# A change to a kernel

A Trainium2 kernel in raw Bass. Each change is traced through the code before it is run; then its result is given, and at the end why.

## The inputs

The reference program's inputs, by name, type and shape:

~~~text
x: float32 [2, 2048, 640]
ctx_2048: float32 [2, 77, 1024]
fside_Bx4x4_0: float32 [2, 4, 4]
L0_xattn_w_q: float32 [640, 640]
L0_xattn_w_k: float32 [1024, 640]
L0_xattn_w_v: float32 [1024, 640]
L0_xattn_w_k_ip: float32 [1024, 640]
L0_xattn_w_v_ip: float32 [1024, 640]
L0_xattn_w_out: float32 [640, 640]
L0_xattn_b_out: float32 [640]
~~~

## The kernel

This version passes the check below.

~~~python
from contextlib import ExitStack
import concourse.bass as bass
from concourse import mybir
F32 = mybir.dt.float32
F32R = mybir.dt.float32r
ALU = mybir.AluOpType
ACT = mybir.ActivationFunctionType
AX_X = mybir.AxisListType.X
P = 128
BATCH, SEQ, D, C = 2, 2048, 640, 1024
HEADS, DH = 20, 32
DUMMY, IP = 4, 4
TOKENS = 77
TEXT = TOKENS - DUMMY - IP
IMG = DUMMY + IP
IMG_PAD = 32
CTX_COLS = 2 * TEXT + IMG_PAD
BOXES = 4
GRID_W, GRID_H = 64, 32
NEG = -10000.0
SCALE = float(DH) ** -0.5
KD = D // P
KC = C // P
SQ = 32
KEYS = 96
KB = KEYS // SQ
QB = P // SQ
HG = P // DH
GW = HG * TOKENS
W = 512
QT = W // P
TILES = SEQ // W
UNITS = BATCH * TILES * KD
AHEAD_Q, AHEAD_S = 2, 1
LATE = KD
K_SLOTS, V_SLOTS, AHEAD_K = 2, 3, 2
V_SLOT, V_ROUND = (0, 1, 2, 0, 2), (0, 0, 0, 1, 1)
V_OLD = {3: 0, 4: 2}
V_OLD_STEP = {2: 3, 3: 4}
X_JOBS = {0: (0, 1, 2), 1: (3, 4)}
FIRST_X_STEPS = (1, 2)
WO_JOBS = {4: (0,), 5: (1,), 6: (2,), 7: (3,), 8: (4,)}
BEHIND_OUT = KD + 1
def xattn_kernel(nc, x, ctx, bbox, grid, eye, w_q, w_k, w_v, w_k_ip, w_v_ip, w_out, b_out, out):
    es = ExitStack()
    at = {}
    LINE, ROW = 64, W * 4
    top = [-(-nc.sbuf_base // ROW) * ROW]
    def sb(name, shape, dt=F32):
        at[name] = top[0]
        n = 4
        for s in shape[1:]:
            n *= s
        top[0] += -(-n // LINE) * LINE
        assert top[0] <= nc.sbuf_usable_end, (name, top[0], nc.sbuf_usable_end)
        return nc.alloc_sbuf_tensor_at(name, shape, dt, offset=at[name])
    def over(name, owner, shape, offset=0):
        return nc.alloc_sbuf_tensor_at(name, shape, F32, offset=at[owner] + offset)
    def sem(name):
        return es.enter_context(nc.semaphore(name))
    with es:
        x_hi = sb("x_hi", [P, BATCH, KD, W], F32R)
        x_lo = sb("x_lo", [P, BATCH, KD, W], F32R)
        o_hi = sb("o_hi", [P, BATCH, KD, W], F32R)
        o_lo = sb("o_lo", [P, BATCH, KD, W], F32R)
        prob_k = sb("prob_k", [P, 2, QB, QT * HG, SQ])
        prob = sb("prob", [P, 2, QT * HG, KEYS])
        prob_t = sb("prob_t", [P, 2, KB, QT * HG, SQ])
        q = sb("q", [P, 2, W])
        assert top[0] % ROW == 0
        wq_hi = sb("wq_hi", [P, KD, D], F32R)
        wq_lo = sb("wq_lo", [P, KD, D], F32R)
        wo_hi = sb("wo_hi", [P, KD, D], F32R)
        wo_lo = sb("wo_lo", [P, KD, D], F32R)
        stage = sb("stage", [P, KD, D])
        v = sb("v", [P, BATCH, D])
        k = sb("k", [P, BATCH, KD, TOKENS])
        eye_sb = sb("eye_sb", [P, P + BATCH * IMG])
        ident = eye_sb[:, 0:P]
        fold = eye_sb[:, P:P + BATCH * IMG].rearrange("p (b n) -> p b n", b=BATCH)
        vt = sb("vt", [P, BATCH, TOKENS])
        mask = sb("mask", [P, BATCH, TILES, QT, IMG])
        bias = sb("bias", [P, KD])
        box = sb("box", [P, BATCH, BOXES, 4])
        grid_sb = sb("grid_sb", [P, 1 + TILES * QT])
        text_max = sb("text_max", [P, 2, QT, HG])
        img_max = sb("img_max", [P, 2, QT, HG])
        den = sb("den", [P, 2, 2, QT * HG])
        rden = sb("rden", [P, 2, 2, QT * HG])
        scratch = sb("scratch", [P, BATCH * TILES * QT * (2 * BOXES + 1) + 2 * BATCH * BOXES])
        img_part = sb("img_part", [P, 2, P])
        res = sb("res", [P, 2, W])
        half = KD * W * 4
        x0_raw = over("x0_raw", "o_lo", [P, KD, W])
        wk_raw = over("wk_raw", "o_hi", [P, K_SLOTS, KC, P], half)
        wki_raw = over("wki_raw", "o_lo", [P, K_SLOTS, KC, P], half)
        wv_raw = over("wv_raw", "wo_hi", [P, V_SLOTS, KC, P])
        wvi_raw = over("wvi_raw", "wo_lo", [P, V_SLOTS, KC, P])
        ctx_sb = over("ctx_sb", "res", [P, KC, CTX_COLS])
        assert at["res"] + KC * CTX_COLS * 4 <= nc.sbuf_usable_end
        ps = es.enter_context(nc.psum_tensor("ps", [P, 8, 512], F32))
        Q_BANK, OUT_BANK, O_BANK = 4, 5, 7
        LAST_BANKS = [6, 0, 1, 2, 3]
        WARM_BANK, WARM = 3, 11
        V_BANK, PART_COL = 6, 256
        K_BANKS = [5, 6, 5, 5, 5]
        K_PART_BANKS = [6, 6, 5, 5, 5]
        k_places = [ps[:, bank, 0:BATCH * TOKENS].rearrange("p (b n) -> p b n", b=BATCH) for bank in K_BANKS]
        v_place = ps[:, V_BANK, 0:BATCH * TOKENS].rearrange("p (b n) -> p b n", b=BATCH)
        v_turned = ps[0:TOKENS, V_BANK, 0:BATCH * P].rearrange("p (b n) -> p b n", b=BATCH)
        stage_loaded = [sem(f"stage_loaded{k}") for k in range(KD)]
        stage_hi = sem("stage_hi")
        stage_lo = sem("stage_lo")
        x0_loaded = [sem(f"x0_loaded{k}") for k in range(KD)]
        x0_hi = sem("x0_hi")
        x0_lo = sem("x0_lo")
        grid_loaded = sem("grid_loaded")
        eye_loaded = sem("eye_loaded")
        bias_loaded = sem("bias_loaded")
        ctx_loaded = sem("ctx_loaded")
        wk_loaded = [sem(f"wk_loaded{s}") for s in range(K_SLOTS)]
        wk0_loaded = [sem(f"wk0_loaded{h}") for h in range(2)]
        wki_loaded = [sem(f"wki_loaded{s}") for s in range(K_SLOTS)]
        wv_loaded = [sem(f"wv_loaded{s}") for s in range(V_SLOTS)]
        wvi_loaded = [sem(f"wvi_loaded{s}") for s in range(V_SLOTS)]
        k_part_made = sem("k_part_made")
        k_part_copied = sem("k_part_copied")
        v_part_made = sem("v_part_made")
        v_part_copied = sem("v_part_copied")
        zeros_set = sem("zeros_set")
        mask_step = sem("mask_step")
        kt_made = sem("kt_made")
        k_copied = sem("k_copied")
        vt_made = sem("vt_made")
        vt_copied = sem("vt_copied")
        v_made = sem("v_made")
        v_copied = sem("v_copied")
        q_made = sem("q_made")
        q_copied = sem("q_copied")
        scores_made = sem("scores_made")
        scores_used = sem("scores_used")
        text_max_done = sem("text_max_done")
        img_max_done = sem("img_max_done")
        shifted = sem("shifted")
        exp_done = sem("exp_done")
        sums_done = sem("sums_done")
        rden_done = sem("rden_done")
        prob_done = sem("prob_done")
        turned = sem("turned")
        moved = [sem(f"moved{k}") for k in range(2)]
        o_made = sem("o_made")
        o_hi_done = sem("o_hi_done")
        o_lo_done = sem("o_lo_done")
        out_made = sem("out_made")
        res_loaded = [sem(f"res_loaded{k}") for k in range(2)]
        late_loaded = [sem(f"late_loaded{k}") for k in range(LATE)]
        finished = sem("finished")
        stored = [sem(f"stored{k}") for k in range(2)]
        def place(c):
            return (c // KD) % BATCH, c // (BATCH * KD), c % KD
        def turns(prologue, step, epilogue):
            prologue()
            for c in range(UNITS):
                step(c)
            epilogue()
        def exists(c):
            return 0 <= c < UNITS
        def is_early(c):
            return c < KD
        def is_late(c):
            return c >= UNITS - LATE
        def moves(c):
            return 16 * QB * KB * (c // 2 + 1)
        def q_bank(c):
            return O_BANK if c == 1 else Q_BANK
        def out_bank(c):
            return Q_BANK if c == UNITS - BEHIND_OUT - 1 else OUT_BANK
        def out_tile(c):
            if is_late(c):
                k = c - (UNITS - LATE)
                return stage[:, k, 0:W], late_loaded[k], 16
            return res[:, c % 2, :], res_loaded[c % 2], 16 * (c // 2 + 1)
        def step_jobs(c):
            if c in WO_JOBS:
                jobs = [("w_out", g) for g in WO_JOBS[c]]
            else:
                jobs = []
            first = c - c % KD + KD
            return [("x", first + k) for k in X_JOBS.get(c % KD, ()) if exists(first + k)] + jobs
        JOBS = [("w_q", g) for g in range(KD)] + [j for c in range(UNITS) for j in step_jobs(c)]
        NUMBER = {job: n for n, job in enumerate(JOBS)}
        block = es.enter_context(nc.Block())
        @block.sync
        def _(sp):
            def load(job):
                what, n = job
                src, width = {"w_q": (w_q, D), "w_out": (w_out, D), "x": (x, W)}[what]
                number = NUMBER[job]
                if number >= KD:
                    sp.wait_ge(stage_lo, number - KD + 1)
                sp.dma_start(stage[:, number % KD, 0:width], src[n]).then_inc(stage_loaded[number % KD], 16)
            def load_k(g, dst, src, loaded):
                if g >= K_SLOTS:
                    sp.wait_ge(kt_made, g - K_SLOTS + 1)
                sp.dma_start(dst[:, g % K_SLOTS, :, :], src[g]).then_inc(loaded[g % K_SLOTS], 16)
            def load_v(g, dst, src, loaded):
                if g in V_OLD:
                    sp.wait_ge(vt_made, V_OLD[g] + 1)
                sp.dma_start(dst[:, V_SLOT[g], :, :], src[g]).then_inc(loaded[V_SLOT[g]], 16)
            def move(c, kb):
                sp.wait_ge(turned, c + 1)
                if c >= 2:
                    sp.wait_ge(o_made, c - 1)
                for a in range(QB):
                    sp.dma_start(prob_k[SQ * kb:SQ * kb + SQ, c % 2, a, :, :],
                                 prob_t[SQ * a:SQ * a + SQ, c % 2, kb, :, :]).then_inc(moved[c % 2], 16)
            def residual(c):
                tile, loaded, _ = out_tile(c)
                if c < 2:
                    sp.wait_ge(vt_made, KD)
                elif is_late(c):
                    sp.wait_ge(stage_lo, len(JOBS))
                else:
                    sp.wait_ge(stored[c % 2], 16 * (c // 2))
                sp.dma_start(tile, x[c]).then_inc(loaded, 16)
            def store(c):
                sp.wait_ge(finished, c + 1)
                sp.dma_start(out[c], out_tile(c)[0]).then_inc(stored[c % 2], 16)
            def prologue():
                load(("w_q", 0))
                for kt in range(KD):
                    sp.dma_start(x0_raw[:, kt, :], x[kt]).then_inc(x0_loaded[kt], 16)
                load(("w_q", 1))
                sp.dma_start(ctx_sb[:, :, :], ctx).then_inc(ctx_loaded, 16)
                load_k(0, wki_raw, w_k_ip, wki_loaded)
                for half in range(2):
                    kts = slice(KC // 2 * half, KC // 2 * half + KC // 2)
                    sp.dma_start(wk_raw[:, 0, kts, :], w_k[0].rearrange("p (k n) -> p k n", n=P)[:, kts, :]).then_inc(wk0_loaded[half], 16)
                sp.dma_start(grid_sb[:, :], grid).then_inc(grid_loaded, 16)
                sp.dma_start(box[:, :, :, :], bbox).then_inc(grid_loaded, 16)
                sp.dma_start(eye_sb[:, :], eye).then_inc(eye_loaded, 16)
                load_k(1, wk_raw, w_k, wk_loaded)
                load_k(1, wki_raw, w_k_ip, wki_loaded)
                load(("w_q", 2))
                load_v(0, wv_raw, w_v, wv_loaded)
                load_k(2, wk_raw, w_k, wk_loaded)
                load_k(2, wki_raw, w_k_ip, wki_loaded)
                load(("w_q", 3))
                load_v(0, wvi_raw, w_v_ip, wvi_loaded)
                load(("w_q", 4))
                load_k(3, wk_raw, w_k, wk_loaded)
                load_k(3, wki_raw, w_k_ip, wki_loaded)
                load_k(4, wk_raw, w_k, wk_loaded)
                load_k(4, wki_raw, w_k_ip, wki_loaded)
                load_v(1, wv_raw, w_v, wv_loaded)
                load_v(1, wvi_raw, w_v_ip, wvi_loaded)
            def step(c):
                if exists(c - BEHIND_OUT - 1):
                    store(c - BEHIND_OUT - 1)
                for job in step_jobs(c):
                    load(job)
                if c == 1:
                    load_v(2, wv_raw, w_v, wv_loaded)
                    load_v(2, wvi_raw, w_v_ip, wvi_loaded)
                    sp.dma_start(bias[:, :], b_out).then_inc(bias_loaded, 16)
                if c in V_OLD_STEP:
                    load_v(V_OLD_STEP[c], wv_raw, w_v, wv_loaded)
                    load_v(V_OLD_STEP[c], wvi_raw, w_v_ip, wvi_loaded)
                if exists(c - BEHIND_OUT + 1):
                    residual(c - BEHIND_OUT + 1)
                for kb in range(2):
                    move(c, kb)
            def epilogue():
                for c in range(UNITS - LATE, UNITS):
                    residual(c)
                for c in range(UNITS - BEHIND_OUT - 1, UNITS):
                    store(c)
                    if c + 2 < UNITS - LATE:
                        residual(c + 2)
                for k in range(2):
                    sp.wait_ge(stored[k], 16 * (UNITS // 2))
            turns(prologue, step, epilogue)
        @block.gpsimd
        def _(pool):
            def low(job):
                what, n = job
                slot = stage[:, NUMBER[job] % KD, :]
                pool.wait_ge(stage_hi, NUMBER[job] + 1)
                if what == "x":
                    b, _, kt = place(n)
                    nc.gpsimd.tensor_tensor(x_lo[:, b, kt, :], slot[:, 0:W], x_hi[:, b, kt, :].bitcast(F32),
                                            ALU.subtract).then_inc(stage_lo, 1)
                else:
                    hi, lo = {"w_q": (wq_hi, wq_lo), "w_out": (wo_hi, wo_lo)}[what]
                    nc.gpsimd.tensor_tensor(lo[:, n, :], slot, hi[:, n, :].bitcast(F32), ALU.subtract).then_inc(stage_lo, 1)
            def prologue():
                pool.wait_ge(stage_lo, 2)
                low(("w_q", 2))
            def step(c):
                par = c % 2
                pool.wait_ge(rden_done, c + 1)
                e = prob[:, par, :, :]
                nc.gpsimd.tensor_tensor(e[:, :, 0:TEXT], e[:, :, 0:TEXT],
                                        rden[:, par, 0, :].unsqueeze(2).to_broadcast([P, QT * HG, TEXT]), ALU.mult)
                nc.gpsimd.tensor_tensor(e[:, :, TEXT:TOKENS], e[:, :, TEXT:TOKENS],
                                        rden[:, par, 1, :].unsqueeze(2).to_broadcast([P, QT * HG, IMG]),
                                        ALU.mult).then_inc(prob_done, 1)
                if c < 2:
                    low(("w_q", 3 + c))
                if c - 1 in FIRST_X_STEPS:
                    for job in step_jobs(c - 2):
                        low(job)
                elif c > max(FIRST_X_STEPS):
                    for job in step_jobs(c - 1):
                        low(job)
            turns(prologue, step, lambda: None)
        @block.scalar
        def _(act):
            def high(job):
                what, n = job
                number = NUMBER[job]
                slot = stage[:, number % KD, :]
                act.wait_ge(stage_loaded[number % KD], 16 * (number // KD + 1))
                if what == "x":
                    b, _, kt = place(n)
                    if n >= 2 * KD:
                        act.wait_ge(q_made, (n // KD - 1) * KD)
                    nc.scalar.activation(x_hi[:, b, kt, :], slot[:, 0:W], ACT.Copy).then_inc(stage_hi, 1)
                else:
                    hi = {"w_q": wq_hi, "w_out": wo_hi}[what]
                    nc.scalar.activation(hi[:, n, :], slot, ACT.Copy).then_inc(stage_hi, 1)
            def copy_q(c):
                act.wait_ge(q_made, c + 1)
                if c >= 2:
                    act.wait_ge(scores_made, c - 1)
                nc.scalar.activation(q[:, c % 2, :], ps[:, q_bank(c), :], ACT.Copy, scale=SCALE).then_inc(q_copied, 1)
            def exp(c):
                act.wait_ge(shifted, c + 1)
                nc.scalar.activation(prob[:, c % 2, :, 0:TOKENS], prob[:, c % 2, :, 0:TOKENS], ACT.Exp).then_inc(exp_done, 1)
            def move_rest(c):
                act.wait_ge(turned, c + 1)
                if c >= 2:
                    act.wait_ge(o_made, c - 1)
                for a in range(QB):
                    act.dma_start(prob_k[2 * SQ:2 * SQ + SQ // 2, c % 2, a, :, :],
                                  prob_t[SQ * a:SQ * a + SQ // 2, c % 2, 2, :, :]).then_inc(moved[c % 2], 16)
            def copy_k_part(g):
                act.wait_ge(k_part_made, g + 1)
                nc.scalar.activation(img_part[:, 0, :], ps[:, K_PART_BANKS[g], PART_COL:PART_COL + P], ACT.Copy).then_inc(k_part_copied, 1)
            def copy_v_part(g):
                act.wait_ge(v_part_made, g + 1)
                nc.scalar.activation(img_part[:, 1, :], ps[:, V_BANK, PART_COL:PART_COL + P], ACT.Copy).then_inc(v_part_copied, 1)
            def copy_k(g):
                act.wait_ge(kt_made, g + 1)
                nc.scalar.activation(k[:, :, g, :], k_places[g], ACT.Copy).then_inc(k_copied, 1)
            def copy_vt(g):
                act.wait_ge(vt_made, g + 1)
                if g > 0:
                    act.wait_ge(v_made, g)
                nc.scalar.activation(vt[:, :, :], v_place, ACT.Copy).then_inc(vt_copied, 1)
            def copy_v(g):
                act.wait_ge(v_made, g + 1)
                nc.scalar.activation(v[0:TOKENS, :, P * g:P * g + P], v_turned, ACT.Copy).then_inc(v_copied, 1)
            def o_high(c):
                b, t, g = place(c)
                act.wait_ge(o_made, c + 1)
                if c >= 2 * KD:
                    act.wait_ge(out_made, (c // KD - 1) * KD)
                nc.scalar.activation(o_hi[:, b, g, :], ps[:, O_BANK, :], ACT.Copy).then_inc(o_hi_done, 1)
            def prologue():
                high(("w_q", 0))
                for kt in range(KD):
                    act.wait_ge(x0_loaded[kt], 16)
                    nc.scalar.activation(x_hi[:, 0, kt, :], x0_raw[:, kt, :], ACT.Copy).then_inc(x0_hi, 1)
                high(("w_q", 1))
                copy_q(0)
                copy_k_part(0)
                copy_k(0)
                copy_q(1)
                high(("w_q", 2))
                copy_k_part(1)
                exp(0)
                copy_k(1)
                copy_k_part(2)
                high(("w_q", 3))
            def step(c):
                if c <= KD:
                    if c + AHEAD_K < KD:
                        copy_k(c + AHEAD_K)
                    if c > 0:
                        copy_v_part(c - 1)
                    if c > 2:
                        o_high(c - 2)
                    if c > 0:
                        copy_vt(c - 1)
                        copy_v(c - 1)
                    if c == 0:
                        copy_q(c + AHEAD_Q)
                    exp(c + AHEAD_S)
                    if c > 0:
                        copy_q(c + AHEAD_Q)
                    if c == 2:
                        o_high(c - 2)
                    if c in FIRST_X_STEPS:
                        for job in step_jobs(c - 1):
                            high(job)
                    if c + AHEAD_K + 1 < KD:
                        copy_k_part(c + AHEAD_K + 1)
                else:
                    o_high(c - 2)
                    if exists(c + AHEAD_S):
                        exp(c + AHEAD_S)
                    if exists(c + AHEAD_Q):
                        copy_q(c + AHEAD_Q)
                if c == 0:
                    high(("w_q", 4))
                move_rest(c)
                if c > max(FIRST_X_STEPS):
                    for job in step_jobs(c):
                        high(job)
            def epilogue():
                for c in range(UNITS - 2, UNITS):
                    o_high(c)
            turns(prologue, step, epilogue)
        @block.vector
        def _(dve):
            def shift_text(c):
                b, t, g = place(c)
                par = c % 2
                s = ps[:, 0:HG, 0:GW].rearrange("p h (q k) -> p q h k", k=TOKENS)
                e = prob[:, par, :, :].rearrange("p (q h) k -> p q h k", h=HG)
                dve.wait_ge(scores_made, c + 1)
                nc.vector.tensor_reduce(text_max[:, par, :, :], s[:, :, :, 0:TEXT], AX_X, ALU.max).then_inc(text_max_done, 1)
                if c >= 2:
                    dve.wait_ge(turned, c - 1)
                nc.vector.tensor_tensor(e[:, :, :, TEXT:TOKENS], s[:, :, :, TEXT:TOKENS],
                                        mask[:, b, t, :, :].unsqueeze(2).to_broadcast([P, QT, HG, IMG]), ALU.add)
                dve.wait_ge(text_max_done, c + 1)
                nc.vector.tensor_tensor(e[:, :, :, 0:TEXT], s[:, :, :, 0:TEXT],
                                        text_max[:, par, :, :].unsqueeze(3).to_broadcast([P, QT, HG, TEXT]),
                                        ALU.subtract).then_inc(scores_used, 1)
            def shift_img(c):
                par = c % 2
                e = prob[:, par, :, TEXT:TOKENS]
                m = img_max[:, par, :, :].rearrange("p q h -> p (q h)")
                dve.wait_ge(scores_used, c + 1)
                nc.vector.tensor_reduce(m, e, AX_X, ALU.max).then_inc(img_max_done, 1)
                dve.wait_ge(img_max_done, c + 1)
                nc.vector.tensor_tensor(e, e, m.unsqueeze(2).to_broadcast([P, QT * HG, IMG]),
                                        ALU.subtract).then_inc(shifted, 1)
            def sums(c):
                par = c % 2
                e = prob[:, par, :, :]
                dve.wait_ge(exp_done, c + 1)
                nc.vector.tensor_reduce(den[:, par, 0, :], e[:, :, 0:TEXT], AX_X, ALU.add)
                nc.vector.tensor_reduce(den[:, par, 1, :], e[:, :, TEXT:TOKENS], AX_X, ALU.add).then_inc(sums_done, 1)
                dve.wait_ge(sums_done, c + 1)
                if c >= 2:
                    dve.wait_ge(prob_done, c - 1)
                nc.vector.reciprocal(rden[:, par, :, :], den[:, par, :, :]).then_inc(rden_done, 1)
            def turn(c):
                dve.wait_ge(prob_done, c + 1)
                if c >= 2:
                    dve.wait_ge(moved[c % 2], moves(c - 2))
                nc.vector.transpose(prob_t[:, c % 2, :, :, :].rearrange("p k n r -> p n k r"),
                                    prob[:, c % 2, :, :].rearrange("p n (k r) -> p n k r", r=SQ)).then_inc(turned, 1)
            def o_low(c):
                b, t, g = place(c)
                dve.wait_ge(o_hi_done, c + 1)
                nc.vector.tensor_tensor(o_lo[:, b, g, :], ps[:, O_BANK, :], o_hi[:, b, g, :].bitcast(F32),
                                        ALU.subtract).then_inc(o_lo_done, 1)
            def finish(c, bank=None):
                tile, loaded, n = out_tile(c)
                dve.wait_ge(out_made, c + 1)
                dve.wait_ge(loaded, n)
                if c == 0:
                    dve.wait_ge(bias_loaded, 16)
                if bank is None:
                    bank = out_bank(c)
                nc.vector.scalar_tensor_tensor(out=tile, in0=ps[:, bank, :],
                                               scalar=bias[:, c % KD:c % KD + 1], in1=tile,
                                               op0=ALU.add, op1=ALU.add).then_inc(finished, 1)
            def masks():
                steps = [0]
                def then(ins):
                    steps[0] += 1
                    ins.then_inc(mask_step, 1)
                    dve.wait_ge(mask_step, steps[0])
                blocks = [P, BATCH, TILES * QT, BOXES]
                gx = grid_sb[:, 0:1]
                gy = grid_sb[:, 1:].unsqueeze(1).unsqueeze(3).to_broadcast(blocks)
                cells = BATCH * TILES * QT
                inside = scratch[:, 0:cells * BOXES].rearrange("p (b t m) -> p b t m", b=BATCH, m=BOXES)
                test = scratch[:, cells * BOXES:2 * cells * BOXES].rearrange("p (b t m) -> p b t m", b=BATCH, m=BOXES)
                any_in = scratch[:, 2 * cells * BOXES:2 * cells * BOXES + cells].rearrange("p (b t) -> p b t", b=BATCH)
                in_x = scratch[:, 2 * cells * BOXES + cells:].rearrange("p (s b m) -> p s b m", s=2, b=BATCH)
                edge = [box[:, :, :, k] for k in range(4)]
                m = mask[:, :, :, :, :].rearrange("p b t q k -> p b (t q) k")
                dve.wait_ge(grid_loaded, 32)
                nc.vector.tensor_scalar(in_x[:, 0], edge[0], gx, None, ALU.is_le)
                nc.vector.tensor_scalar(in_x[:, 1], edge[2], gx, None, ALU.is_ge)
                nc.vector.tensor_tensor(inside, gy, edge[1].unsqueeze(2).to_broadcast(blocks), ALU.is_ge)
                then(nc.vector.tensor_tensor(test, gy, edge[3].unsqueeze(2).to_broadcast(blocks), ALU.is_le))
                nc.vector.tensor_tensor(in_x[:, 0], in_x[:, 0], in_x[:, 1], ALU.mult)
                then(nc.vector.tensor_tensor(inside, inside, test, ALU.mult))
                then(nc.vector.tensor_tensor(inside, inside, in_x[:, 0].unsqueeze(2).to_broadcast(blocks), ALU.mult))
                nc.vector.tensor_scalar(m[:, :, :, DUMMY:IMG], inside, -NEG, NEG, ALU.mult, ALU.add)
                then(nc.vector.tensor_reduce(any_in, inside, AX_X, ALU.max))
                then(nc.vector.tensor_scalar(m[:, :, :, 0:DUMMY], any_in.unsqueeze(3).to_broadcast([P, BATCH, TILES * QT, DUMMY]),
                                             NEG, None, ALU.mult))
            def w_q_low(g):
                dve.wait_ge(stage_hi, g + 1)
                nc.vector.tensor_tensor(wq_lo[:, g, :], stage[:, g, :], wq_hi[:, g, :].bitcast(F32),
                                        ALU.subtract).then_inc(stage_lo, 1)
            def prologue():
                nc.vector.memset(q[:, 0, 0:P], 0.0).then_inc(zeros_set, 1)
                nc.vector.memset(prob[:, :, :, TOKENS:KEYS], 0.0)
                w_q_low(0)
                for kt in range(KD):
                    dve.wait_ge(x0_hi, kt + 1)
                    nc.vector.tensor_tensor(x_lo[:, 0, kt, :], x0_raw[:, kt, :], x_hi[:, 0, kt, :].bitcast(F32),
                                            ALU.subtract).then_inc(x0_lo, 1)
                w_q_low(1)
                masks()
                shift_text(0)
                shift_img(0)
                sums(0)
            def step(c):
                if exists(c + AHEAD_S):
                    shift_text(c + AHEAD_S)
                    shift_img(c + AHEAD_S)
                if c > 2:
                    o_low(c - 2)
                turn(c)
                if exists(c + AHEAD_S):
                    sums(c + AHEAD_S)
                if c == 2:
                    o_low(c - 2)
                if exists(c - BEHIND_OUT):
                    finish(c - BEHIND_OUT)
            def epilogue():
                finish(UNITS - BEHIND_OUT)
                for c in range(UNITS - 2, UNITS):
                    o_low(c)
                for c in range(UNITS - KD, UNITS):
                    finish(c, LAST_BANKS[c % KD])
            turns(prologue, step, epilogue)
        @block.tensor
        def _(pe):
            whole = range(3 * KD)
            def product(bank, w_hi, w_lo, m_hi, m_lo, b, g, n, by_kind=True):
                kind, kt = divmod(n, KD) if by_kind else (n % 3, n // 3)
                w, m = ((w_hi, m_hi), (w_lo, m_hi), (w_hi, m_lo))[kind]
                return nc.tensor.matmul(ps[:, bank, :], w[:, g, P * kt:P * kt + P], m[:, b, kt, :],
                                        start=(n == 0), stop=(n == 3 * KD - 1))
            def make_q(c, part):
                b, t, g = place(c)
                for n in part:
                    if n == 0:
                        if c >= 2:
                            pe.wait_ge(q_copied, c)
                        if c < KD:
                            pe.wait_ge(stage_hi, NUMBER[("w_q", c)] + 1)
                        elif g == 0:
                            pe.wait_ge(stage_hi, NUMBER[("x", c + KD - 1)] + 1)
                    if c == 0 and n % 3 == 0:
                        pe.wait_ge(x0_hi, n // 3 + 1)
                    if c >= KD and g == 0 and n == 2 * KD:
                        pe.wait_ge(stage_lo, NUMBER[("x", c + KD - 1)] + 1)
                    if c < KD and n == (1 if c == 0 else KD):
                        pe.wait_ge(stage_lo, NUMBER[("w_q", c)] + 1)
                    if c == 0 and n % 3 == 2:
                        pe.wait_ge(x0_lo, n // 3 + 1)
                    last = product(q_bank(c), wq_hi, wq_lo, x_hi, x_lo, b, g, n, c > 0)
                    if n == 3 * KD - 1:
                        last.then_inc(q_made, 1)
            def make_scores(c):
                b, t, g = place(c)
                pe.wait_ge(q_copied, c + 1)
                if c < KD:
                    pe.wait_ge(k_copied, c + 1)
                if c >= 1:
                    pe.wait_ge(scores_used, c)
                for n in range(QT):
                    for j in range(HG):
                        rows = slice(DH * j, DH * j + DH)
                        for half in range(2):
                            at = P // 2 * half
                            last = nc.tensor.matmul(ps[at:at + P // 2, j, TOKENS * n:TOKENS * n + TOKENS],
                                                    q[rows, c % 2, P * n + at:P * n + at + P // 2],
                                                    k[rows, b, g, :], start=True, stop=True)
                last.then_inc(scores_made, 1)
            def make_o(c):
                b, t, g = place(c)
                pe.wait_ge(moved[c % 2], moves(c))
                if c < KD:
                    pe.wait_ge(v_copied, c + 1)
                if c >= 1:
                    pe.wait_ge(o_lo_done, c)
                p_k = prob_k[0:TOKENS, c % 2, :, :, :].rearrange("p a (n h) r -> p n a h r", h=HG)
                for j in range(HG):
                    last = nc.tensor.matmul(ps[DH * j:DH * j + DH, O_BANK, :],
                                            v[0:TOKENS, b, P * g + DH * j:P * g + DH * j + DH], p_k[:, :, :, j, :],
                                            start=True, stop=True)
                last.then_inc(o_made, 1)
            def make_out(c, part=whole):
                b, t, g = place(c)
                if part[0] == 0:
                    if c < KD:
                        pe.wait_ge(stage_hi, NUMBER[("w_out", g)] + 1)
                    if c == 0:
                        pe.wait_ge(k_copied, KD)
                        pe.wait_ge(o_hi_done, KD - 1)
                    elif out_bank(c) == Q_BANK:
                        pe.wait_ge(q_copied, UNITS)
                    else:
                        pe.wait_ge(finished, c if out_bank(c - 1) == OUT_BANK else c - 1)
                for n in part:
                    if g == 0 and n == KD - 1:
                        pe.wait_ge(o_hi_done, c + KD)
                    if c < KD and n == KD:
                        pe.wait_ge(stage_lo, NUMBER[("w_out", g)] + 1)
                    if g == 0 and n >= 2 * KD:
                        pe.wait_ge(o_lo_done, c + n - 2 * KD + 1)
                    last = product(out_bank(c), wo_hi, wo_lo, o_hi, o_lo, b, g, n)
                    if n == 3 * KD - 1:
                        last.then_inc(out_made, 1)
            def make_last(g, kts):
                pe.wait_ge(o_lo_done, UNITS - KD + kts[-1] + 1)
                for n in whole[3 * kts[0]:3 * kts[-1] + 3]:
                    last = product(LAST_BANKS[g], wo_hi, wo_lo, o_hi, o_lo, BATCH - 1, g, n, False)
                if kts[-1] == KD - 1:
                    last.then_inc(out_made, 1)
            def text_part(dst, raw, kts=range(KC)):
                for kt in kts:
                    text = ctx_sb[:, kt, 0:BATCH * TEXT].rearrange("p (b n) -> p b n", b=BATCH)
                    nc.tensor.matmul(dst[:, :, 0:TEXT], raw[:, kt, :], text, start=(kt == 0), stop=(kt == KC - 1))
            def image_part(bank, raw, made):
                for kt in range(KC):
                    rows = slice(IMG_PAD * (kt % 4), IMG_PAD * (kt % 4) + IMG_PAD)
                    last = nc.tensor.matmul(ps[rows, bank, PART_COL:PART_COL + P], ctx_sb[:, kt, BATCH * TEXT:CTX_COLS],
                                            raw[:, kt, :], start=(kt < 4), stop=(kt >= 4))
                last.then_inc(made, 1)
            def k_text(g, kts=range(KC)):
                if g == 0:
                    pe.wait_ge(wk0_loaded[kts[0] * 2 // KC], 16)
                else:
                    pe.wait_ge(wk_loaded[g % K_SLOTS], 16 * ((g + 1) // K_SLOTS))
                if g == 1:
                    pe.wait_ge(k_part_copied, 1)
                if g >= 2:
                    pe.wait_ge(k_copied, g if g > 2 else 1)
                text_part(k_places[g], wk_raw[:, g % K_SLOTS, :, :], kts)
            def k_image(g):
                pe.wait_ge(wki_loaded[g % K_SLOTS], 16 * (g // K_SLOTS + 1))
                image_part(K_PART_BANKS[g], wki_raw[:, g % K_SLOTS, :, :], k_part_made)
            def k_fold(g):
                if g == 0:
                    pe.wait_ge(eye_loaded, 16)
                pe.wait_ge(k_part_copied, g + 1)
                nc.tensor.matmul(k_places[g][:, :, TEXT:TOKENS], img_part[:, 0, :], fold,
                                 start=True, stop=True).then_inc(kt_made, 1)
            def v_text(g):
                pe.wait_ge(wv_loaded[V_SLOT[g]], 16 * (V_ROUND[g] + 1))
                if g >= 1:
                    pe.wait_ge(v_copied, g)
                text_part(v_place, wv_raw[:, V_SLOT[g], :, :])
            def v_image(g):
                pe.wait_ge(wvi_loaded[V_SLOT[g]], 16 * (V_ROUND[g] + 1))
                image_part(V_BANK, wvi_raw[:, V_SLOT[g], :, :], v_part_made)
            def v_fold(g):
                pe.wait_ge(v_part_copied, g + 1)
                nc.tensor.matmul(v_place[:, :, TEXT:TOKENS], img_part[:, 1, :], fold, start=True, stop=True).then_inc(vt_made, 1)
            def v_turn(g):
                pe.wait_ge(vt_copied, g + 1)
                for b in range(BATCH):
                    last = nc.tensor.transpose(v_turned[:, b, :], vt[:, b, :], ident)
                last.then_inc(v_made, 1)
            def prologue():
                pe.wait_ge(zeros_set, 1)
                for n in range(WARM):
                    nc.tensor.matmul(ps[:, WARM_BANK, 0:P], q[:, 0, 0:P], q[:, 0, 0:P], start=True, stop=True)
                make_q(0, whole)
                make_q(1, whole[0:7])
                pe.wait_ge(ctx_loaded, 16)
                k_image(0)
                for half in range(2):
                    k_text(0, range(KC // 2 * half, KC // 2 * half + KC // 2))
                k_fold(0)
                make_q(1, whole[7:11])
                make_scores(0)
                make_q(1, whole[11:15])
                k_text(1)
                k_image(1)
                k_text(2)
                k_fold(1)
                k_image(2)
            def early_step(c):
                make_scores(c + AHEAD_S)
                if c > 2:
                    make_o(c - 2)
                if c + AHEAD_K < KD:
                    k_fold(c + AHEAD_K)
                if c == 0:
                    make_q(c + AHEAD_Q, whole)
                else:
                    if c < 3:
                        v_text(c - 1)
                    v_image(c - 1)
                    make_q(c + AHEAD_Q, whole[0:4])
                    v_fold(c - 1)
                    make_q(c + AHEAD_Q, whole[4:9])
                    v_turn(c - 1)
                    make_q(c + AHEAD_Q, whole[9:15])
                if c == 2:
                    make_o(c - 2)
                if c < 2:
                    k_text(c + AHEAD_K + 1)
                    k_image(c + AHEAD_K + 1)
                elif c < KD:
                    v_text(c)
            def late_step(c):
                if exists(c + AHEAD_S):
                    make_scores(c + AHEAD_S)
                make_o(c - 2)
                make_out(c - BEHIND_OUT)
            def step(c):
                if c <= KD:
                    early_step(c)
                elif c >= UNITS - AHEAD_Q:
                    late_step(c)
                elif c == BEHIND_OUT:
                    make_out(0, whole[0:KD - 1])
                    make_scores(c + AHEAD_S)
                    make_o(c - 2)
                    make_q(c + AHEAD_Q, whole)
                    make_out(0, whole[KD - 1:])
                else:
                    make_scores(c + AHEAD_S)
                    make_o(c - 2)
                    make_q(c + AHEAD_Q, whole)
                    make_out(c - BEHIND_OUT)
            def epilogue():
                make_out(UNITS - BEHIND_OUT)
                make_o(UNITS - 2)
                pe.wait_ge(scores_used, UNITS)
                for g in range(KD - 1):
                    make_last(g, range(0, KD - 2))
                make_o(UNITS - 1)
                for g in range(KD - 1):
                    make_last(g, range(KD - 2, KD - 1))
                for g in range(KD - 1):
                    make_last(g, range(KD - 1, KD))
                make_last(KD - 1, range(0, KD))
            turns(prologue, step, epilogue)
def kernel(x, ctx_2048, fside_Bx4x4_0, L0_xattn_w_q, L0_xattn_w_k, L0_xattn_w_v, L0_xattn_w_k_ip,
           L0_xattn_w_v_ip, L0_xattn_w_out, L0_xattn_b_out):
    import numpy as np
    import concourse.bacc as bacc
    from concourse.bass_utils import run_bass_kernel_spmd
    xs = np.arange(GRID_W, dtype=np.float32) / np.float32(GRID_W - 1)
    ys = np.arange(GRID_H, dtype=np.float32) / np.float32(GRID_H - 1)
    p = np.arange(P)
    blocks = np.arange(TILES * QT)
    grid = np.concatenate([xs[p % GRID_W][:, None], ys[2 * blocks[None, :] + p[:, None] // GRID_W]], axis=1)
    def blocks_of(w):
        return np.asarray(w).reshape(-1, P, KD, P).transpose(2, 1, 0, 3).reshape(KD, P, -1)
    tokens = np.asarray(ctx_2048).reshape(BATCH, TOKENS, KC, P).transpose(3, 2, 0, 1)
    text = tokens[:, :, :, 0:TEXT].reshape(P, KC, BATCH * TEXT)
    fold = ((p % IMG_PAD)[:, None] == np.arange(BATCH * IMG)).reshape(P, BATCH, IMG)
    image = tokens[:, :, :, TEXT:].reshape(P, KC, BATCH * IMG)
    arrays = {
        "x": np.asarray(x).reshape(BATCH, TILES, W, KD, P).transpose(1, 0, 3, 4, 2).reshape(UNITS, P, W),
        "ctx": np.concatenate([text, image, np.zeros((P, KC, IMG_PAD - BATCH * IMG), np.float32)], axis=2),
        "bbox": np.broadcast_to(np.asarray(fside_Bx4x4_0)[None], (P, BATCH, BOXES, 4)),
        "grid": grid,
        "eye": np.concatenate([np.eye(P), fold.reshape(P, -1)], axis=1).astype(np.float32),
        "w_q": blocks_of(L0_xattn_w_q), "w_k": blocks_of(L0_xattn_w_k), "w_v": blocks_of(L0_xattn_w_v),
        "w_k_ip": blocks_of(L0_xattn_w_k_ip), "w_v_ip": blocks_of(L0_xattn_w_v_ip), "w_out": blocks_of(L0_xattn_w_out),
        "b_out": np.asarray(L0_xattn_b_out).reshape(KD, P).T,
    }
    arrays = {k: np.ascontiguousarray(a) for k, a in arrays.items()}
    nc = bacc.Bacc("TRN2", target_bir_lowering=False, num_devices=1)
    args = {k: nc.dram_tensor(f"in_{k}", a.shape, F32, kind="ExternalInput").ap() for k, a in arrays.items()}
    out = nc.dram_tensor("out_tiles", (UNITS, P, W), F32, kind="ExternalOutput").ap()
    xattn_kernel(nc, **args, out=out)
    r = run_bass_kernel_spmd(nc, [{f"in_{k}": a for k, a in arrays.items()}], core_ids=[0])
    got = np.asarray(r.results[0]["out_tiles"])
    return np.ascontiguousarray(got.reshape(TILES, BATCH, KD, P, W).transpose(1, 0, 4, 2, 3).reshape(BATCH, SEQ, D))
~~~

## The check

Each version is built for the chip and then run in the instruction-level simulator with its race detector on. The run must end, and the outputs must be finite and agree with the reference within bounds. A version can fail by a data race, a semaphore race, a deadlock, NaN or inf, wrong values, a read of memory that it has not written, or a refusal by the build. The simulator fills memory that was never written with NaN and refuses most reads of bytes that still belong to an earlier tile. The race detector takes semaphore waits and drains, with what follows from them, as order. Queue order serves between TensorE's matmuls and transposes, except in the row-tile case below; on another engine it does not order a compute instruction's write after an earlier compute instruction's read, whatever the distance. It also counts as data races, when nothing orders them, two engines on one PSUM bank and 32-partition quadrant, reads included; two matmuls from different row tiles of one tiling mode into one bank and quadrant; and two Pool instructions in which different Q7 cores both read or both write the same 16 partitions, the cores being counted from each operand's start partition. A wait on an engine's compute instruction covers its earlier compute instructions. Most reads of SBUF or PSUM bytes last written under another tensor's name are refused, padding included.

## Change 1, to the kernel above

~~~diff
--- before.py
+++ after.py
@@ -387,7 +387,7 @@
                 if c <= KD:
                     if c + AHEAD_K < KD:
                         copy_k(c + AHEAD_K)
-                    if c > 0:
+                    if c > 2:
                         copy_v_part(c - 1)
                     if c > 2:
                         o_high(c - 2)
@@ -406,6 +406,7 @@
                             high(job)
                     if c + AHEAD_K + 1 < KD:
                         copy_k_part(c + AHEAD_K + 1)
+                        copy_v_part(c)
                 else:
                     o_high(c - 2)
                     if exists(c + AHEAD_S):
@@ -664,9 +665,13 @@
                 pe.wait_ge(wv_loaded[V_SLOT[g]], 16 * (V_ROUND[g] + 1))
                 if g >= 1:
                     pe.wait_ge(v_copied, g)
+                if g < 2:
+                    pe.wait_ge(v_part_copied, g + 1)
                 text_part(v_place, wv_raw[:, V_SLOT[g], :, :])
             def v_image(g):
                 pe.wait_ge(wvi_loaded[V_SLOT[g]], 16 * (V_ROUND[g] + 1))
+                if g >= 1:
+                    pe.wait_ge(v_copied, g)
                 image_part(V_BANK, wvi_raw[:, V_SLOT[g], :, :], v_part_made)
             def v_fold(g):
                 pe.wait_ge(v_part_copied, g + 1)
@@ -681,15 +686,15 @@
                 for n in range(WARM):
                     nc.tensor.matmul(ps[:, WARM_BANK, 0:P], q[:, 0, 0:P], q[:, 0, 0:P], start=True, stop=True)
                 make_q(0, whole)
-                make_q(1, whole[0:7])
+                make_q(1, whole[0:9])
                 pe.wait_ge(ctx_loaded, 16)
                 k_image(0)
                 for half in range(2):
                     k_text(0, range(KC // 2 * half, KC // 2 * half + KC // 2))
                 k_fold(0)
-                make_q(1, whole[7:11])
+                make_q(1, whole[9:12])
                 make_scores(0)
-                make_q(1, whole[11:15])
+                make_q(1, whole[12:15])
                 k_text(1)
                 k_image(1)
                 k_text(2)
@@ -698,6 +703,7 @@
             def early_step(c):
                 make_scores(c + AHEAD_S)
                 if c > 2:
+                    v_image(c - 1)
                     make_o(c - 2)
                 if c + AHEAD_K < KD:
                     k_fold(c + AHEAD_K)
@@ -706,17 +712,16 @@
                 else:
                     if c < 3:
                         v_text(c - 1)
-                    v_image(c - 1)
-                    make_q(c + AHEAD_Q, whole[0:4])
                     v_fold(c - 1)
-                    make_q(c + AHEAD_Q, whole[4:9])
+                    make_q(c + AHEAD_Q, whole[0:5])
                     v_turn(c - 1)
-                    make_q(c + AHEAD_Q, whole[9:15])
+                    make_q(c + AHEAD_Q, whole[5:15])
                 if c == 2:
                     make_o(c - 2)
                 if c < 2:
                     k_text(c + AHEAD_K + 1)
                     k_image(c + AHEAD_K + 1)
+                    v_image(c)
                 elif c < KD:
                     v_text(c)
             def late_step(c):
~~~

### Trace

1. The diff, hunk by hunk.
 - ACT `step`: `copy_v_part(c - 1)` at the head now runs only for `c > 2`, so in steps 3, 4, 5.
 - ACT `step`: `copy_v_part(c)` is added after `copy_k_part(c + AHEAD_K + 1)`, under `c + 3 < 5`, so in steps 0 and 1. It touches `img_part[:, 1]`, bank 6 columns 256:384, `v_part_made` and `v_part_copied`.
 - PE `v_text`: new wait `v_part_copied >= g + 1` for g < 2. PE `v_image`: new wait `v_copied >= g` for g >= 1.
 - PE prologue: `make_q(1)` is cut at 9 and 12 instead of 7 and 11.
 - PE `early_step`: `v_image(c - 1)` moves ahead of `make_o` for c > 2, and `v_image(c)` is added at the end of steps 0 and 1. The old `v_image` is gone, and the pieces of `make_q` become 0:5 and 5:15.

2. Does each index still occur once and in order? On PE, `v_image(0)` comes at the end of step 0 and `v_image(1)` at the end of step 1. Step 2 has neither branch (`c > 2` and `c < 2` are both false). Then come 2, 3, 4 in steps 3, 4, 5. On ACT, `copy_v_part` 0 and 1 come in steps 0 and 1, none in step 2 (2 + 3 = 5 is not below 5), then 2, 3, 4. Five of each, in ascending order, so `g + 1` is the right count on both semaphores.

3. Bank 6 in PE order, starting with step 0. Is `v_image(0)` free to write while ACT may read K data there? The earlier ACT reads of bank 6 are `copy_k_part(0)`, `copy_k_part(1)` and `copy_k(1)`. `k_fold(1)` waited `k_part_copied >= 2`, and `make_scores(1)`, earlier in step 0, waited `k_copied >= 2`. All three reads are finished, and `k_image(3)` just before uses bank 5.

4. Next write: `v_text(0)` in step 1 starts at column 0, but it is the same bank and the same quadrants that `copy_v_part(0)` reads. The new `pe.wait_ge(v_part_copied, g + 1)` with value 1 separates them. `v_fold(0)` repeats that wait. `copy_vt(0)` waits `vt_made >= 1`, and `v_turn(0)` waits `vt_copied >= 1`. `copy_v(0)` then reads columns 0:256, and the next bank-6 write, `v_image(1)`, waits `v_copied >= 1`. Without that new wait, `v_image(1)` would collide with `copy_v(0)`; with it, the pair is ordered.

5. Step 2: `v_text(1)` waits `v_copied >= 1` and `v_part_copied >= 2`. Fold and turn follow as before, then `v_text(2)` waits `v_copied >= 2`. Step 3: `v_image(2)` writes with no ACT read outstanding, and `copy_v_part(2)` reads after `v_part_made >= 3`. `make_o(1)` meanwhile writes bank 7. The next bank-6 write is `v_fold(2)`, which waits `v_part_copied >= 3`. For g >= 2, `v_text(g)` precedes its image, so the missing wait there is not needed; steps 4 and 5 repeat this, and step 5 issues no further `v_text`.

6. Written bits. Can the image-before-text order spoil a sum? The PSUM page of the Trainium skill states that a first matmul clears bits, not data, over its bank and quadrants. `image_part` sets `start` for kt 0 to 3, one per 32-row quadrant, and accumulates kt 4 to 7 with no other bank-6 matmul between. Its group is complete before `v_text(0)` starts at kt 0, and ACT has already copied the part out. `v_text` runs its eight matmuls without interruption, and `v_fold` then overwrites its own columns with `start=True`. No open group is cut.

7. `img_part[:, 1]`. Could `copy_v_part(1)` overwrite what `v_fold(0)` still reads? It waits `v_part_made >= 2`, raised by `v_image(1)`, which PE issues after `v_fold(0)`; the TensorE page says matmuls complete in program order. `copy_k_part` uses the other half, `img_part[:, 0]`.

8. Raw weights. `v_image(0)` waits `wvi_loaded[0] >= 16`. SP issues that load in its prologue before `load_k(3)`, behind only `load_k(2)`'s `kt_made >= 1`. `v_image(1)` needs slot 1, the last prologue load, behind `load_k(4)`, which needs `kt_made >= 3` from `k_fold(2)` in PE step 0. `v_image(2)` needs SP step 1's load, which is issued before SP's `move(1, ...)`. `v_image(3)` waits 32 on slot 0: SP step 2 reloads it after `vt_made >= 1`, which follows the reads of `v_image(0)`. `v_image(4)` waits 32 on slot 2, reloaded in SP step 3 after `vt_made >= 3`, past `v_image(2)`. Each lower count was waited on by PE before the second load could be issued, so no wait can be met by the wrong increments.

9. Deadlock, ACT step 0: it now stops in `copy_v_part(0)` until PE ends step 0. PE there needs `q_copied >= 2`, `k_copied >= 2`, `scores_used >= 1`, `k_part_copied >= 3`, then `k_copied >= 3` for `k_text(3)`. The last comes from `copy_k(2)`, at the head of ACT step 0. `make_q(2)` needs `stage_hi >= 3` and `stage_lo >= 3`, from the ACT and Pool prologues. `high(("w_q", 4))` and `move_rest(0)` sit behind the new copy, but nothing PE does in step 0 waits for them.

10. ACT step 1 stops in `copy_v_part(1)`. PE needs `k_copied >= 4` (`copy_k(3)`, head of the step), `v_copied >= 1` (`copy_v(0)`, earlier in the step) and `stage_lo >= 4` for `make_q(3)` at n = 5. The last is `low(("w_q", 3))` in Pool step 0, which needs `rden_done >= 1` and `stage_hi >= 4` from the ACT prologue. The `high` calls for x 5 to 7 need stage loads behind `stage_lo >= 3` only. `exp(2)` needs `scores_made >= 3`, issued at the top of PE step 1. No cycle.

11. Steps 3 to 5: ACT takes `copy_v_part(c - 1)`, then `o_high(c - 2)`, and PE issues `v_image(c - 1)`, then `make_o(c - 2)`, so the orders match. `v_image` is now ahead of the wait on `moved`, and its weights are issued by SP before the moves concerned, so nothing circular forms. `v_fold(2)` needs only `copy_v_part(2)`, at the head of ACT step 3.

12. `make_q(1)`: the pieces 0:9, 9:12, 12:15 cover 15. The wait at n = 5 was already in the first piece, and `x_lo` (n >= 10) was waited on in full by `make_q(0)`. Bank 7 has no other writer until `make_o(0)`. In later steps 0:5 and 5:15 also cover 15. For `make_q(5)`, the `stage_lo` wait at n = 10 still lies after `v_turn(2)`, as before, so that dependency is unmoved.

13. Reuse of overlaid bytes. `w_out` group 0 overwrites `wv_raw` slot 0 in ACT step 4, after `copy_vt(3)` waited `vt_made >= 4`; `wo_lo` follows through `stage_hi`. `res` is loaded over `ctx_sb` only after `vt_made >= 5`, and every `v_image` precedes its `v_fold`. Moving images earlier only widens these margins.

14. Weighing. No fault remains. The riskiest new access is `v_image(1)` writing bank 6 right after ACT reads the turned V there, closed by `pe.wait_ge(v_copied, g)`; next is `v_text(0)` against `copy_v_part(0)`, closed by the new `v_part_copied` wait. The forecast is that the version passes.

Verdict before the run: it passes the check (chance of passing: 95 in 100).

### Result

The version passed the check. It also gave the right result on a Trainium2 chip.

## Why change 1 passed

A near version failed with a data race:

~~~text
PsumBankConflict: PSUM bank conflict (core 0): PE WRITE(ps) and the earlier Activation READ(ps) both use PSUM bank 6, partitions 0-31, and nothing orders them: the earlier instruction is Activation instruction #22 and engine PE is only synchronized with Activation instructions through #21.
Prior Instruction I-1105 : ACT Activation wait:S[v_part_made]>=1 out=[dt.float32@img_part_75_set+128:[[256, 128], [1, 128]]] in=[dt.float32@ps_set+3328:[[4096, 128], [1, 128]], 0, 1, 0] func=ActivationFunctionType.Copy  update:S[v_part_copied]++1
[cut]
~~~

From that version to this one:

~~~diff
--- before.py
+++ after.py
@@ -666,4 +666,6 @@
                 if g >= 1:
                     pe.wait_ge(v_copied, g)
+                if g < 2:
+                    pe.wait_ge(v_part_copied, g + 1)
                 text_part(v_place, wv_raw[:, V_SLOT[g], :, :])
             def v_image(g):
~~~

The weak point is bank 6 once `v_image(0)` runs before `v_text(0)`. `copy_v_part(0)` then reads columns 256:384 of all 128 partitions, while `v_text(0)` writes only columns below 154. The rule that decides is the PSUM page's: two engines may not use one bank and 32-partition quadrant at once, whatever the columns. The check counts the same.

The near version lacked `pe.wait_ge(v_part_copied, g + 1)` in `v_text`. Its message names Activation instruction #22 with `wait:S[v_part_made]>=1`. Counting 17 in the ACT prologue, then `copy_k(2)`, `copy_q(2)`, `exp(1)` and `copy_k_part(3)`, #22 is `copy_v_part(0)`. PE was synchronized through #21 because `k_fold(3)` had just waited `k_part_copied >= 4`. The PE write is not named by its call; it is likely `v_text(0)`, since the next wait on that copy stands in `v_fold(0)`, after the text matmuls.

The added wait covers g = 0 and 1, the only images that precede their text. In the starting kernel the text came first, and `v_fold` waited for the copy before the next bank-6 write. The opposite pair, `v_image(1)` against `copy_v(0)`, is held by `pe.wait_ge(v_copied, g)`. The near version was not run on a chip.

The trace in hindsight. The forecast was right. Step 4 decided it: it set `v_text(0)` against `copy_v_part(0)` by bank and quadrant and closed the pair with the line the near version lacked.

One step is false. Step 10 says the loads for x 5 to 7 are "behind `stage_lo >= 3` only"; SP also stands behind `load_k(4)`, which waits `kt_made >= 3`. `k_fold(2)` in PE step 0 supplies that, so the order still closes.

The simulator run settles the deadlock questions of steps 9 to 11 for this version. No step rested on left-out lines.

To carry over. When a PSUM partial product is moved ahead of another product in the same bank, check that the next TensorE write there waits for the other engine's copy, even if the columns are disjoint, and do not count a wait that comes only after that write.
